# A change to a kernel

A Trainium2 kernel in raw Bass. Each change is traced through the code before it is run; then its result is given, and at the end why.

## The inputs

From the reference program:

~~~python
kernel_name = 'mk_macaron_d2_jaxref_r8_62f761'
~~~

The reference program's inputs, by name, type and shape:

~~~text
L0_attn_x: float32 [4, 512, 128]
L0_attn_qkv_w: float32 [3072, 128]
L0_attn_out_w: float32 [128, 1024]
L0_attn_bias_p: float32 [16, 1, 1]
L0_attn_bias_a: float32 [16, 1, 1]
L0_attn_rope_freqs: float32 [32]
L0_ffn_gate_w: float32 [32, 128]
L0_ffn_gate_b: float32 [32]
L0_ffn_w1: float32 [32, 129, 512]
L0_ffn_w2: float32 [32, 513, 128]
L1_attn_Wq: float32 [128, 128]
L1_attn_Wk: float32 [128, 128]
L1_attn_Wv: float32 [128, 128]
L1_attn_Wo: float32 [128, 128]
L1_ffn_w_gate: float32 [352, 128]
L1_ffn_w_up: float32 [352, 128]
L1_ffn_w_down: float32 [128, 352]
~~~

## The kernel

This version passes the check below. Parts that the changes do not touch are left out, as marked.

~~~python
import math
from contextlib import ExitStack
import numpy as np
import concourse.bass as bass
from concourse import mybir
F32 = mybir.dt.float32
I32 = mybir.dt.int32
F32R = mybir.dt.float32r
ALU = mybir.AluOpType
ACT = mybir.ActivationFunctionType
AX = mybir.AxisListType
P = 128
B, S, D = 4, 512, 128
NT = B * S // P
TB = S // P
# ... lines 16 to 22 left out
BIG = 3.0e38
SLOPES = [2.0 ** (-0.5 * (h + 1)) for h in range(16)]
def at(e, sem, value):
    if isinstance(value, int) and value <= 0:
        return
    e.wait_ge(sem, value)
class Chain:
    def __init__(self, e, sem):
        self.e, self.sem, self.n = e, sem, 0
    def __call__(self, ins):
        ins.then_inc(self.sem, 1)
        self.n += 1
        self.e.wait_ge(self.sem, self.n)
def build(nc, a, out, stop=99):
    ctx = ExitStack()
    with ctx:
        def sb(name, shape, dt=F32):
            return ctx.enter_context(nc.sbuf_tensor(name, shape, dt))
        def sem(name):
            return ctx.enter_context(nc.semaphore(name))
        x = sb("x", [P, NT, D])
        xn = sb("xn", [P, NT, D])
        xT = sb("xT", [P, NT * P])
        wgu = sb("wgu", [P, 2 * I4])
        wd = sb("wd", [P, 3, D])
        ident = sb("ident", [P, P])
# ... lines 49 to 54 left out
        gat = sb("gat", [P, 4, S])
        prob, rest = gat[:, 0, :], gat[:, 1, :]
        CT = gat[:, 2, :].rearrange("p (t m) -> p t m", t=TB)
# ... lines 58 to 63 left out
        cosT = sb("cosT", [P, S])
        sinT = sb("sinT", [P, S])
# ... lines 66 to 70 left out
        qkscale = sb("qkscale", [P, 2])
        hmask = sb("hmask", [P, 16])
        hmask4 = sb("hmask4", [P, 4])
        st = sb("st", [P, NT, 6])
        mv = sb("mv", [P, NT, 2])
        std = sb("std", [P, NT])
        rstd = sb("rstd", [P, NT])
# ... lines 78 to 84 left out
        PS = ctx.enter_context(nc.psum_tensor("PS", [P, 8, 512], F32))
# ... lines 86 to 95 left out
        PT0 = own(phase2, "PT0", [P, 2, 2, 4, S])
        T0 = own(phase2, "T0", [P, 2, 896])
        LNB = own(phase2, "LNB", [P, 2, 896])
        kcs = own(phase2, "kcs", [P, 2, S])
        QS0 = own(phase2, "QS0", [P, 2, 2, S], F32R)
        KH0 = own(phase2, "KH0", [P, 2, 2, S], F32R)
        KL0 = own(phase2, "KL0", [P, 2, 2, S], F32R)
        xflat = xn[:, :, :].rearrange("p t d -> p (t d)")
        SS0 = xflat[:, 0:2 * S].rearrange("p (r s) -> p r s", r=2)
        RB0 = xflat[:, 2 * S:3 * S].rearrange("p (t m) -> p t m", t=4)
        V0 = gat[:, 0, :].rearrange("p (k m) -> p k m", k=4)
        COSP = (xflat[:, 3 * S:4 * S], kcs[:, 0, :])
# ... lines 108 to 114 left out
        PT1 = own(phase1, "PT1", [P, 2, 4, 4, S])
        QK1 = own(phase1, "QK1", [P, 2, 2, B * S])
        V1 = own(phase1, "V1", [P, NT, D])
        Q4 = own(phase1, "Q4", [P, 2, S])
        K4 = own(phase1, "K4", [P, 2, S], F32R)
        QP1 = own(phase1, "QP1", [P, 2, 4, S], F32R)
        VS1 = own(phase1, "VS1", [P, 2, 4, 4, 32])
        D1 = own(phase1, "D1", [P, S])
        wo1 = own(phase1, "wo1", [P, 4, D])
        wqkv1 = own(phase1, "wqkv1", [P, 3, D])
        wq1, wk1, wv1 = (wqkv1[:, k, :] for k in range(3))
        SS1, RB1 = SS0, RB0
        OT1 = OT0
        phase1.close()
        q_xs, q_m, q_e = (own(phase1, n, [P, 2, 2 * I4]) for n in ("q_xs", "q_m", "q_e"))
        q_sc, q_ri = (own(phase1, n, [P, 2, 2 * I4 // BLK]) for n in ("q_sc", "q_ri"))
        f_sg, f_h = (own(phase1, n, [P, 2, 2, I4]) for n in ("f_sg", "f_h"))
        f_hq = own(phase1, "f_hq", [P, 2, 2, I4P])
        f_hT = own(phase1, "f_hT", [P, 2, 2, 3, P])
        phase1.close()
        s_bar = sem("stage_ended")
        s_dve, s_act, s_pool = sem("dve_own"), sem("act_own"), sem("pool_own")
        s_ldx, s_ldc, s_ldf = sem("x_loaded"), sem("constants_loaded"), sem("fp4_weights_loaded")
        s_ldg = sem("gate_loaded")
# ... lines 139 to 145 stand in the diff
        s_h, s_hg, s_htp, s_hT = sem("hidden_in_psum"), sem("hidden_ready"), sem("hiddenT_in_psum"), sem("hiddenT_ready")
        s_ops, s_oG, s_o2, s_o, s_y0, s_y0a = (sem("expert_out_in_psum"), sem("expert_out_ready"), sem("out_sorted_in_psum"),
                                               sem("out_sorted_ready"), sem("moe_y_in_psum"), sem("moe_y_added"))
        s_wq, s_wtp, s_wcp = sem("fp4_weights_quantised"), sem("fp4_weights_in_psum"), sem("fp4_weights_ready")
        s_trig, s_trg = sem("angles_ready"), sem("trig_ready")
        s_q1, s_q2 = sem("quant_scaled"), sem("quant_ready")
        s_gu, s_sg, s_hm, s_tph, s_hqT, s_dn, s_fa = (sem("gate_up_in_psum"), sem("silu_ready"), sem("h_ready"), sem("hqT_in_psum"),
                                                      sem("hqT_ready"), sem("down_in_psum"), sem("down_added"))
        s_eps, s_pad,  s_wo1z, s_d1 = (sem("eps_ready"), sem("pads_zeroed"), sem("wo1_zeroed"),
                                            sem("key_minus_query_ready"))
        s_out = sem("out_stored")
        block = ctx.enter_context(nc.Block())
# ... lines 158 to 194 stand in the diff
                e.wait_ge(s_xT, 4 * l + b + 1)
                last = e.matmul(PS[32 * b:32 * b + 32, 4, :], gwT[:, :], xT[:, b * S:(b + 1) * S], start=True, stop=True)
            last.then_inc(s_lg, 1)
            e.wait_ge(s_C, r + 1)
            for t in range(TB):
                last = e.transpose(PS[:, 5, t * P:(t + 1) * P], prob[:, t * P:(t + 1) * P], ident[:, :])
            last.then_inc(s_ctp, 1)
            e.wait_ge(s_CT, r + 1)
            for b in range(B):
                for t in range(TB):
                    last = e.matmul(PS[:, 6, b * P:(b + 1) * P], xn[:, TB * b + t, :], CT[:, t, :],
                                    start=(t == 0), stop=(t == TB - 1))
# ... lines 207 to 210 left out
            def layer1(g):
                at(e, s_hg, NG * r + g - 1)
                e.wait_ge(s_w[g], (64 if g == 0 else 32) + 16 * r)
                e.matmul(PS[:, g % 2, :], sel1[:, g, :], b1p[:, :], start=True, stop=False, skip_group_check=True)
                for j in range(EG):
                    ex = EG * g + j
                    last = e.matmul(PS[32 * j:32 * j + B, g % 2, :], mT[:, ex, :], w1_sb[:, ex, :],
                                    start=False, stop=True, skip_group_check=True)
                last.then_inc(s_h, 1)
            def hidden_t(g):
                e.wait_ge(s_hg, NG * r + g + 1)
                at(e, s_hT, NG * r + g - 1)
                for c in range(NC1):
                    last = e.transpose(PS[:, 2 + g % 2, c * P:(c + 1) * P], hsb[:, g % 2, c::NC1], ident[:, :])
                last.then_inc(s_htp, 1)
            def layer2(g):
                e.wait_ge(s_hT, NG * r + g + 1)
                at(e, s_oG, NG * r + g - 1)
                e.matmul(PS[:, 4 + g % 2, 0:D], sel1[:, g, :], b2p[:, :], start=True, stop=False, skip_group_check=True)
                for c in range(NC1):
                    for j in range(EG):
                        last = e.matmul(PS[32 * j:32 * j + B, 4 + g % 2, 0:D], hT[:, g % 2, c, 32 * j:32 * j + B],
                                        w2_sb[:, EG * g + j, c, :], start=False, stop=(c == NC1 - 1), skip_group_check=True)
# ... lines 234 to 236 left out
                if g + 1 < NG:
                    layer1(g + 1)
                hidden_t(g)
                if g >= 1:
                    layer2(g - 1)
            layer2(NG - 1)
            e.wait_ge(s_oG, NG * (r + 1))
            for g in range(NG):
                last = e.matmul(PS[:, 6, 0:D], selg[:, g, :], oG[:, g, :], start=(g == 0), stop=(g == NG - 1))
            last.then_inc(s_o2, 1)
            e.wait_ge(s_o, r + 1)
            for t in range(TB):
# ... lines 249 to 255 stand in the diff
            e.activation(gat[:, 2, :], PS[:, 5, :], ACT.Copy).then_inc(s_CT, 1)
            for g in range(NG):
                e.wait_ge(s_h, NG * r + g + 1)
# ... lines 259 to 265 stand in the diff
            ch(e.tensor_scalar(prob, PS[:, 4, :], gb[:, 0:1], None, ALU.add))
            e.tensor_reduce(col[:, 0:1], prob, AX.X, ALU.max, negate=True).then_inc(s_nm, 1)
            e.wait_ge(s_ex, r + 1)
            ch(e.reciprocal(col[:, 2:3], col[:, 1:2]))
            ch(e.tensor_scalar(prob, prob, col[:, 2:3], None, ALU.mult))
            ch(e.max(top[:, :], prob))
            ch(e.match_replace(rest, top[:, :], prob, 0.0))
            e.tensor_tensor(prob, prob, rest, ALU.subtract).then_inc(s_C, 1)
            e.wait_ge(s_mps, r + 1)
            for b in range(B):
                last = e.tensor_copy(mT[:, :, b], PS[:, 6, b * P + 32 * b:b * P + 32 * b + E])
            last.then_inc(s_mT, 1)
# ... lines 278 to 295 left out
            for t in range(TB):
                e.wait_ge(s_y0, TB * r + t + 1)
# ... lines 298 to 327 left out
        NH = NT // 2
# ... lines 329 to 332 left out
        def q_operands(m):
            kind, k = ORDER[m]
            if kind == "x":
                src = dst = blocks(xn[:, TB * k:TB * k + TB, :].rearrange("p t d -> p (t d)"))
                n = S
# ... lines 338 to 357 left out
        def fp4_pe(e, r, l):
            def xt(b):
                e.wait_ge(s_q2, quantised("x", b, r))
                at(e, s_xT, 4 * l + b)
                for t in range(TB):
                    last = e.transpose(PS[:, 0, t * P:(t + 1) * P], xn[:, TB * b + t, :], ident[:, :])
                last.then_inc(s_tp, 1)
            def gate_up(p):
                e.wait_ge(s_xT, 4 * l + p // 2 + 1)
                at(e, s_hm, NH * r + p)
                for k in range(2):
                    t = 2 * p + k
                    lhs = xT[:, t * P:(t + 1) * P]
# ... lines 371 to 373 left out
            def h_t(p):
                e.wait_ge(s_q2, quantised("h", p, r))
                at(e, s_hqT, NH * r + p)
                for k in range(2):
                    for c in range(3):
                        last = e.transpose(PS[:, 6 + k, c * P:(c + 1) * P], f_hq[:, p % 2, k, c * P:(c + 1) * P], ident[:, :])
                last.then_inc(s_tph, 1)
            def down(p):
                e.wait_ge(s_hqT, NH * r + p + 1)
                q = p // 2
                if p % 2 == 0:
                    at(e, s_fa, B * r + q - 1)
                    if q == 1:
                        e.wait_ge(s_xT, 4 * l + B)
                for k in range(2):
                    o = (2 * p + k) % TB * D
                    for c in range(3):
                        last = e.matmul(PS[:, 1 - q % 2, o:o + D], f_hT[:, p % 2, k, c, :], wd[:, c, :],
                                        start=(c == 0), stop=(c == 2), skip_group_check=True)
                last.then_inc(s_dn, 1)
            fp4_steps(xt, gate_up, h_t, down)
        def fp4_act(e, r, l):
            ln_act(e, l)
            def xt(b):
                e.wait_ge(s_tp, 4 * l + b + 1)
                e.activation(xT[:, b * S:(b + 1) * S], PS[:, 0, :], ACT.Copy).then_inc(s_xT, 1)
            def silu(p):
                e.wait_ge(s_gu, NH * r + p + 1)
                at(e, s_hm, NH * r + p - 1)
                e.activation(f_sg[:, p % 2, :, :], PS[:, 2:4, 0:I4], ACT.Silu).then_inc(s_sg, 1)
            def h_t(p):
                e.wait_ge(s_tph, NH * r + p + 1)
                at(e, s_dn, NH * r + p - 1)
                e.activation(f_hT[:, p % 2, :, :, :].rearrange("p k c m -> p k (c m)"), PS[:, 6:8, 0:I4P], ACT.Copy)\
                    .then_inc(s_hqT, 1)
# ... lines 409 to 415 stand in the diff
                at(e, s_q2, NQ * r + m - 1)
                quant_scale(e, ch, src, sc, ri)
                quant_magic(e, ch, src, bc(ri, nb), blocks(xs), blocks(ex.bitcast(I32)), blocks(mm)).then_inc(s_q1, 1)
            def add(q):
# ... lines 420 to 425 stand in the diff
                if kind == "x":
                    e.wait_ge(s_xn, NT * l + TB * (k + 1))
                    quant(m)
                    if k + 2 < B:
                        ln_batch(e, k + 2)
                else:
                    e.wait_ge(s_sg, NH * r + k + 1)
                    e.tensor_tensor(f_h[:, k % 2, :, :], f_sg[:, k % 2, :, :], PS[:, 4:6, 0:I4], ALU.mult).then_inc(s_hm, 1)
                    e.wait_ge(s_hm, NH * r + k + 1)
                    quant(m)
                    if k >= 4 and k % 2 == 0:
                        add(k // 2 - 2)
            add(B - 2)
            add(B - 1)
        def fp4_pool(e, ch, r):
            for m, (kind, k) in enumerate(ORDER):
                src, dst, (xs, ex, mm), (sc, ri) = q_operands(m)
                nb = sc.shape[-1]
                e.wait_ge(s_q1, NQ * r + m + 1)
                if kind == "h" and k >= 2:
                    e.wait_ge(s_tph, NH * r + k - 1)
                ch(e.tensor_tensor(xs, xs, mm, ALU.add))
                ch(e.tensor_tensor(xs, xs, mm, ALU.subtract))
                xb, scb = blocks(xs), bc(sc, nb)
                if kind == "h":
                    xb = xb.rearrange("p (t n) k -> p t n k", t=2)
                    scb = sc.rearrange("p (t n) -> p t n", t=2).unsqueeze(3).broadcast_to([P, 2, nb // 2, BLK])
                e.tensor_tensor(dst, xb, scb, ALU.mult).then_inc(s_q2, 1)
        BOTH = ("scores_in_psum", "scores_ready", "exp_ready", "recip_ready", "recip_spread", "probsT_in_psum",
                "probsT_ready", "rsum_in_psum", "rsum_ready", "v_ready", "out_in_psum", "outT_ready", "y_in_psum", "y_added")
# ... lines 456 to 462 stand in the diff
        names = {(w, n): sem(f"a{w}_{n}") for w in (0, 1) for n in BOTH + ONLY[w]}
        def att_params(w):
            HB = 2 if w == 0 else 4
            width = (lambda qt: S) if w == 0 else (lambda qt: P * (qt + 1))
            return HB, 4 * HB, width, (8 if w == 0 else 4)
        PV_AT, RSUMS_AT, RSUMS_COPY_AT = ((3, 4, 5, 6), (3, 5, 7, 9)), (5, 10), (6, 11)
        OUT_AT, OUT_LAG, Y_AT, Y_LAG, ADD_AT = (0, 12), (2, 1), (1, 14), (2, 1), (3, 15)
        S_BANKS = ((0, 1, 0, 1, 0, 1, 0, 1), (0, 1, 4, 5) * 4)
        T_LAG, EVAC_LAG = 1, 2
        def bank_last(w, u):
            banks = S_BANKS[w]
            return next(d for d in range(1, len(banks) + 1) if banks[(u - d) % len(banks)] == banks[u])
        def g_(w, n):
            return names[(w, n)]
        PT, SS, PP, RB, OT = (PT0, PT1), (SS0, SS1), (PP0, PP1), (RB0, RB1), (OT0, OT1)
        def att_pe(e, w):
            HB, NU, width, NI = att_params(w)
            def scores(n, b, u):
                U = n * NU + u
                at(e, g_(w, "scores_ready"), U - bank_last(w, u) + 1)
                if u == 0:
# ... lines 484 to 486 left out
                    else:
                        e.wait_ge(g_(1, "q_masked"), (n + 1) * 4)
# ... lines 489 to 499 left out
            def proj(n, b, k):
# ... lines 501 to 505 left out
                e.matmul(PS[:, 4 + k, :], wqkv[:, k, :], xT[:, b * S:(b + 1) * S], start=True, stop=True)\
                    .then_inc(g_(0, QK[k] + "_in_psum"), 1)
            def v_proj(n, b, q_before):
# ... lines 509 to 511 left out
                for t in range(TB):
                    last = e.matmul(PS[:, 4, t * P:(t + 1) * P], xT[:, b * S + t * P:b * S + (t + 1) * P],
                                    wqkv[:, 2, :], start=True, stop=True, skip_group_check=True)
                last.then_inc(g_(0, "v_in_psum"), 1)
            def probs_t(n, u):
# ... lines 517 to 520 left out
                for k in range(nk):
                    last = e.transpose(PS[:, 2 + u % 2, k * P:(k + 1) * P], PP[w][:, u % 4, k * P:(k + 1) * P], ident[:, :])
                last.then_inc(g_(w, "probsT_in_psum"), 1)
            def pv(n, b, k):
# ... lines 525 to 530 left out
                for h in range(HB):
                    lhs = V0[:, k, M * h:M * h + M] if w == 0 else VS1[:, b % 2, k, h, :]
                    last = e.matmul(PS[M * h:M * h + M, 6, q0:S], lhs, PT[w][:, b % 2, h, k, q0:S],
                                    start=(k == 0), stop=(k == 3), skip_group_check=True)
                if k == 3:
                    last.then_inc(g_(w, "out_in_psum"), 1)
            def rsums(n):
                e.wait_ge(g_(w, "recip_spread"), n + 1)
                at(e, g_(w, "y_added"), n)
                for t in range(TB):
                    last = e.transpose(PS[:, 7, t * P:(t + 1) * P], RB[w][:, t, :], ident[:, :])
                last.then_inc(g_(w, "rsum_in_psum"), 1)
            def y(n, i, b):
# ... lines 544 to 548 left out
                for t in range(TB):
                    last = e.matmul(PS[:, 7, t * P:(t + 1) * P], OT[w][:, t * P:(t + 1) * P], rhs,
                                    start=True, stop=True, skip_group_check=True)
                last.then_inc(g_(w, "y_in_psum"), 1)
            def body(i):
                for b in range(B):
                    n = i * B + b
                    first = isinstance(i, int) and n == 0
                    last_block = isinstance(i, int) and n == B * NI - 1
                    for u in range(NU):
# ... lines 559 to 562 left out
                        if w == 0:
                            ahead = not (isinstance(i, int) and n + 2 >= B * NI)
                            if u in (0, 2) and ahead:
                                proj(n + 2, (b + 2) % B, 1 if u == 0 else 0)
                            if u == 7:
                                v_proj(n, b, n + 2 if ahead else B * NI - 1)
                        if not first:
                            if u in PV_AT[w]:
                                pv(n - 1, (b - 1) % B, PV_AT[w].index(u))
                            if u == RSUMS_AT[w]:
                                rsums(n - 1)
                        if u == Y_AT[w] and not (isinstance(i, int) and n < Y_LAG[w]):
                            y(n - Y_LAG[w], i if b >= Y_LAG[w] else i - 1, (b - Y_LAG[w]) % B)
                        if u >= T_LAG:
                            probs_t(n, u - T_LAG)
# ... lines 578 to 600 stand in the diff
            body(0)
            with e.Fori(1, NI - 1) as i:
                body(i)
            body(NI - 1)
            for u in range(NU - T_LAG, NU):
                probs_t(B * NI - 1, u)
            if Y_LAG[w] == 2:
                y(B * NI - 2, NI - 1, B - 2)
            for k in range(4):
                pv(B * NI - 1, B - 1, k)
            rsums(B * NI - 1)
            y(B * NI - 1, NI - 1, B - 1)
        def att_act(e, w):
            HB, NU, width, NI = att_params(w)
            def exps(n, u):
# ... lines 616 to 619 left out
                e.activation(PP[w][:, u % 4, 0:wd_], SS[w][:, u % 2, 0:wd_], ACT.Exp, bias=nmax[:, u % 4:u % 4 + 1],
                             scale=-1.0, accum_out=sums[:, u % 4:u % 4 + 1]).then_inc(g_(w, "exp_ready"), 1)
            def evac(n, b, u):
# ... lines 623 to 628 left out
                e.activation(PT[w][:, b % 2, h, 0:nk, qt * P:(qt + 1) * P],
                             PS[:, 2 + u % 2, 0:nk * P].rearrange("p (k m) -> p k m", k=nk), ACT.Copy)\
                    .then_inc(g_(w, "probsT_ready"), 1)
            def rsums(n):
                e.wait_ge(g_(w, "rsum_in_psum"), n + 1)
                at(e, g_(w, "outT_ready"), n)
                e.activation(RS, PS[:, 7, :], ACT.Copy).then_inc(g_(w, "rsum_ready"), 1)
            def v_copy(n):
                at(e, g_(0, "out_in_psum"), n)
                e.wait_ge(g_(0, "v_in_psum"), n + 1)
                e.activation(V0[:, :, :].rearrange("p k m -> p (k m)"), PS[:, 4, :], ACT.Copy).then_inc(g_(0, "v_ready"), 1)
            def high(n, k):
# ... lines 641 to 644 left out
                e.activation(HIGH[k].bitcast(F32R), COSP[k], ACT.Copy).then_inc(g_(0, QK[k] + "_high"), 1)
            def logs(i):
                e.wait_ge(g_(w, "slopes_picked"), i + 1)
                at(e, g_(w, "table_ready"), i)
                for h in range(2):
                    e.activation(LNB[:, h, :], dist[:, :], ACT.Ln, bias=1.0, scale=pa[:, h:h + 1]).then_inc(g_(w, "log_ready"), 1)
            def body(i):
                for b in range(B):
                    n = i * B + b
                    first = isinstance(i, int) and n == 0
                    last_block = isinstance(i, int) and n == B * NI - 1
                    for u in range(NU):
                        exps(n, u)
                        if u >= EVAC_LAG:
                            evac(n, b, u - EVAC_LAG)
                        elif not first:
                            evac(n - 1, b - 1, NU + u - EVAC_LAG)
                        if u == RSUMS_COPY_AT[w] and not first:
                            rsums(n - 1)
                        if w == 0:
                            if u == 0 and not first:
                                v_copy(n - 1)
                            if u in (5, 7) and not (isinstance(i, int) and n + 2 >= B * NI):
                                high(n + 2, 1 if u == 5 else 0)
# ... lines 669 to 688 stand in the diff
                body(i)
            body(NI - 1)
            n = B * NI - 1
            for u in range(NU - EVAC_LAG, NU):
                evac(n, B - 1, u)
            if w == 0:
                v_copy(n)
            rsums(n)
        def att_dve(e, ch, w):
            HB, NU, width, NI = att_params(w)
            def add_max(n, b, u):
                h, qt = u // 4, u % 4
                wd_ = width(qt)
                u0 = 384 - P * qt
                if w == 0:
                    bias, scale = T0[:, h, u0:u0 + wd_], -0.125
                else:
                    bias, scale = D1[:, u0:u0 + wd_], -SLOPES[4 * b + h]
                e.tensor_tensor_reduce(SS[w][:, u % 2, 0:wd_], PS[:, S_BANKS[w][u], 0:wd_], bias,
                                       scale=scale, scalar=BIG, op0=ALU.add, op1=ALU.min,
# ... lines 709 to 734 left out
                else:
                    e.wait_ge(g_(0, QK[k] + "_rotated"), n + 1)
                    e.tensor_tensor(COSP[k], COSP[k], SINP[k], ALU.add).then_inc(g_(0, QK[k] + "_ready"), 1)
            def mask(n, i, b):
                e.wait_ge(s_st1[b % 2], (i * 2 + b // 2) * 128 + 128)
                at(e, g_(w, "scores_in_psum"), (n - 1) * NU)
                for h in range(4):
                    e.tensor_scalar(QP1[:, b % 2, h, :], Q4[:, b % 2, :], hmask4[:, h:h + 1], None, ALU.mult)\
                        .then_inc(g_(1, "q_masked"), 1)
            def add_y(n, i, b):
                e.wait_ge(g_(w, "y_in_psum"), n + 1)
                at(e, g_(w, "y_added"), n)
# ... lines 747 to 752 stand in the diff
                e.tensor_copy(pa[:, 2:4], pcol[:, bass.ds(j, 2)]).then_inc(g_(w, "slopes_picked"), 1)
            def table(i):
                at(e, g_(w, "scores_ready"), i * (B * NU))
                e.wait_ge(g_(w, "log_ready"), 2 * i + 2)
                e.wait_ge(g_(w, "slopes_picked"), i + 1)
                e.tensor_scalar(T0[:, 0, :], LNB[:, 0, :], pa[:, 2:3], None, ALU.mult)
                e.tensor_scalar(T0[:, 1, :], LNB[:, 1, :], pa[:, 3:4], None, ALU.mult).then_inc(g_(w, "table_ready"), 1)
                e.wait_ge(g_(w, "table_ready"), i + 1)
            def body(i):
                for b in range(B):
                    n = i * B + b
                    first = isinstance(i, int) and n == 0
                    last_block = isinstance(i, int) and n == B * NI - 1
                    for u in range(NU):
                        if w == 0 and b == 0 and u == 0:
                            table(i)
                        step(n, b, u, first)
                        if w == 0 and not (isinstance(i, int) and n + 2 >= B * NI):
                            for k, part in {2: ((1, 0), (1, 1), (1, 2)), 3: ((1, 3),), 4: ((0, 0), (0, 1)),
                                            5: ((0, 2),), 6: ((0, 3),)}.get(u, ()):
                                rope(n + 2, k, part)
                        if w == 1 and u == NU - 5 and not last_block:
                            mask(n + 1, i if b < B - 1 else i + 1, (b + 1) % B)
                        if u == OUT_AT[w] and not (isinstance(i, int) and n < OUT_LAG[w]):
                            out_t(n - OUT_LAG[w])
                        if u == ADD_AT[w] and not (isinstance(i, int) and n < Y_LAG[w]):
                            add_y(n - Y_LAG[w], i if b >= Y_LAG[w] else i - 1, (b - Y_LAG[w]) % B)
                        if w == 0 and b == 0 and u == 7 and not (isinstance(i, int) and i == NI - 1):
# ... lines 781 to 796 stand in the diff
                body(i)
            body(NI - 1)
            n = B * NI - 1
            for u in (NU - 2, NU - 1):
                e.wait_ge(g_(w, "exp_ready"), n * NU + u + 1)
                recip(n, u, B - 1)
            if Y_LAG[w] == 2:
                out_t(n - 1)
                add_y(n - 1, NI - 1, B - 2)
            out_t(n)
            add_y(n, NI - 1, B - 1)
        def att_pool(e, ch, w):
            HB, NU, width, NI = att_params(w)
            def low(n, k):
                e.wait_ge(g_(0, QK[k] + "_high"), n + 1)
                e.tensor_tensor(SINP[k], COSP[k], HIGH[k], ALU.subtract).then_inc(g_(0, QK[k] + "_low"), 1)
            def v_part(n, i, b):
                e.tensor_copy(VS1[:, b % 2, :, :, 0:8],
                              V1[:, bass.ds(i * TB, TB), 32 * b:32 * b + 32].rearrange("p k (j d) -> p k j d", j=4))\
                    .then_inc(g_(w, "v_ready"), 1)
            def spread(n, b):
                e.wait_ge(g_(w, "recip_ready"), (n + 1) * NU)
                at(e, g_(w, "rsum_in_psum"), n)
                shape = [P, TB, HB, P // HB]
                e.tensor_tensor(RB[w][:, :, :].rearrange("p t (h m) -> p t h m", h=HB),
                                rsum[:, b % 2, 0:NU].rearrange("p (h t) -> p t h", t=TB).unsqueeze(3).broadcast_to(shape),
                                one[:, 0:1].unsqueeze(2).unsqueeze(3).broadcast_to(shape), ALU.mult).then_inc(g_(w, "recip_spread"), 1)
            def body(i):
                for b in range(B):
                    n = i * B + b
                    last_block = isinstance(i, int) and n == B * NI - 1
                    if not (isinstance(i, int) and n == 0):
# ... lines 829 to 833 left out
                    if w == 0 and not (isinstance(i, int) and n + 2 >= B * NI):
                        low(n + 2, 1)
                        low(n + 2, 0)
                    if last_block:
                        spread(n, b)
            if w == 1:
                ch(e.memset(VS1[:, :, :, :, :], 0.0))
                e.wait_ge(g_(1, "all_v_ready"), B)
                v_part(0, 0, 0)
            else:
                for n in range(2):
                    for k in (1, 0):
                        low(n, k)
            body(0)
            with e.Fori(1, NI - 1) as i:
                body(i)
            body(NI - 1)
        def att0_sp(e):
            NU, NB = 8, 4 * 8
            def weights(i, k):
                src = a["wqkv"][i, :, :] if isinstance(i, int) else a["wqkv"][bass.ds(i, 1), :, :].rearrange("a p m -> (a p) m")
# ... lines 855 to 857 left out
                else:
                    at(e, g_(0, "v_in_psum"), i * 4)
                    e.dma_start(wqkv[:, 2, :], src[:, 2 * P:]).then_inc(g_(0, "v_weights_loaded"), 16)
            def stacks(n, b, k):
                r = b % 2
                for part, src in ((0, HIGH[k]), (1, SINP[k])):
                    e.wait_ge(g_(0, QK[k] + ("_high", "_low")[part]), n + 1)
                    for h in range(2):
                        if k == 0:
                            p0 = 64 * part
                            e.dma_start(QS0[p0:p0 + 64, r, h, :].bitcast(F32), src[h::2, :]).then_inc(g_(0, "q_stacked"), 16)
                        else:
                            dst = (KH0, KL0)[part]
                            for c in (0, 64):
                                e.dma_start(dst[c:c + 64, r, h, :].bitcast(F32), src[h::2, :]).then_inc(g_(0, "k_stacked"), 16)
            def body(i, last):
                for b in range(B):
                    n = i * B + b
                    if b == 0 and not (isinstance(i, int) and i == 0):
# ... lines 877 to 879 left out
                    if not (last and b >= 2):
                        stacks(n + 2, b, 1)
                        stacks(n + 2, b, 0)
            weights(0, 0)
            weights(0, 1)
            for n in range(2):
                for k in (1, 0):
                    stacks(n, n, k)
# ... lines 888 to 890 left out
            body(7, True)
        def att1_sp(e):
            def stacks(n, i, b):
                r = b % 2
                at(e, g_(1, "scores_in_psum"), (n - 1) * 16)
                for k, dst in enumerate((Q4, K4)):
                    for c in range(4):
                        part = c % 2 if k == 0 else c // 2
                        src = QK1[32 * b:32 * b + 32, k, part, bass.ds(i * S, S)]
                        d_ = dst[32 * c:32 * c + 32, r, :]
                        e.dma_start(d_.bitcast(F32) if k else d_, src).then_inc(s_st1[r], 16)
            def body(i, last):
# ... lines 903 to 910 stand in the diff
            body(3, True)
        def selectors(e, ch):
            ch(e.memset(sel1[:, :, :], 0.0))
            e.tensor_copy(sel1[0:E, :, :].rearrange("p g (j b) -> p (g j) b", b=32),
                          ident[0:E, 0:E].unsqueeze(2).broadcast_to([E, E, 32])).then_inc(s_con, 1)
            ch(e.memset(selg[:, :, :], 0.0))
            src = ident[:, :].rearrange("p (j b) -> p b j", b=32)[:, 0:B, :]
            for g in range(NG):
                last = e.tensor_copy(selg[:, g, :].rearrange("p (b e) -> p b e", b=B)[:, :, EG * g:EG * g + EG], src)
            last.then_inc(s_con, 1)
        def consts_pool(e, ch):
            ch(e.memset(ident[:, :], 0.0))
            e.affine_select(out=ident[:, :], in_=ident[:, :], compare_op=ALU.not_equal, fill=1.0, base=0,
# ... lines 924 to 926 left out
            ch(e.iota(cosT[:, :], [[1, S]], base=0, channel_multiplier=0, allow_small_or_imprecise_dtypes=True))
# ... lines 928 to 976 left out
        def prep_pe(e):
            for half in range(2):
                for j in range(4):
# ... lines 980 to 982 left out
                    last = e.transpose(PS[:, 7, j * GR:(j + 1) * GR], wraw[0:GR, 4 * half + j, :], ident[0:GR, 0:GR])
# ... lines 984 to 986 left out
            for c in range(3):
                last = e.transpose(PS[:, 7, c * P:(c + 1) * P], wdraw_p[:, c * P:(c + 1) * P], ident[:, :])
            last.then_inc(s_wtp, 1)
        @block.sync
        def _(sp):
# ... lines 992 to 999 left out
            sp.dma_start(qkscale[:, :], a["qkscale"]).then_inc(s_ldc, 16)
# ... lines 1001 to 1022 left out
            sp.dma_start(wq1, a["Wq"]).then_inc(s_ld1, 16)
            sp.dma_start(wk1, a["Wk"]).then_inc(s_ld1, 16)
            sp.dma_start(wv1, a["Wv"]).then_inc(s_ld1, 16)
# ... lines 1026 to 1033 left out
        def _(pool):
# ... lines 1035 to 1040 left out
            att_pool(pool, ch, 0)
            barrier(pool, 2)
            selectors(pool, ch)
            barrier(pool, 3)
            fp4_pool(pool, ch, 0)
            barrier(pool, 4)
            pool.memset(wo1[:, :, :], 0.0).then_inc(s_wo1z, 1)
            ch(pool.iota(D1[:, :], [[1, S]], base=-384, channel_multiplier=-1, allow_small_or_imprecise_dtypes=True))
            pool.affine_select(out=D1[:, :], in_=D1[:, :], compare_op=ALU.is_ge, fill=-1e30, base=384,
                               pattern=[[-1, S]], channel_multiplier=1).then_inc(s_d1, 1)
            att_pool(pool, ch, 1)
            barrier(pool, 5)
            fp4_pool(pool, ch, 1)
# ... lines 1054 to 1060 stand in the diff
            act.activation(gat[:, 2, :], PS[:, 5, :], ACT.Copy).then_inc(s_CT, 1)
            prep_act(act)
            act.wait_ge(s_wcp, 3)
            for g in range(NG):
                act.wait_ge(s_h, g + 1)
                at(act, s_htp, g - 1)
                act.activation(hsb[:, g % 2, :], PS[:, g % 2, :], ACT.Gelu).then_inc(s_hg, 1)
        @block.scalar
        def _(act):
            act.wait_ge(s_eps, 2)
# ... lines 1071 to 1077 stand in the diff
            barrier(act, 3)
# ... lines 1079 to 1085 stand in the diff
            barrier(act, 6)
        @block.tensor
        def _(pe):
# ... lines 1089 to 1096 stand in the diff
            moe_pe(pe, 1, 2)
# ... lines 1098 to 1105 stand in the diff
            barrier(pe, 6)
        @block.vector
        def _(dve):
            ch = Chain(dve, s_dve)
            dve.memset(b1p[:, :], 0.0).then_inc(s_pad, 1)
            dve.memset(b2p[:, :], 0.0).then_inc(s_pad, 1)
            dve.memset(wdraw_p[:, I4:], 0.0).then_inc(s_pad, 1)
            dve.wait_ge(s_pad, 3)
            dve.wait_ge(s_ldx, 16)
            def prep():
                dve.wait_ge(s_ldf, 32)
# ... lines 1117 to 1131 stand in the diff
            barrier(dve, 6)
_OUT = (B, S, D)
def kernel(**inputs):
    import numpy as _np
    import concourse.bacc as _bacc
    from concourse import mybir as _mybir
    from concourse.bass_utils import run_bass_kernel_spmd as _run
    t = {k: _np.asarray(v) for k, v in inputs.items()}
    qkv = t["L0_attn_qkv_w"].reshape(3, 8, 2, 2, 32, D)
    qk = qkv[:2].transpose(1, 5, 0, 3, 4, 2).reshape(8, D, 2 * P)
    v = qkv[2].transpose(0, 4, 1, 2, 3).reshape(8, D, P)
    qkscale = _np.array([[1.0 / (math.sqrt(8.0) * SLOPES[p // 8]), 1.0] for p in range(P)], _np.float32)
    arrays = {
        "x": t["L0_attn_x"],
        "wqkv": _np.concatenate([qk, v], axis=2),
# ... lines 1147 to 1152 left out
        "qkscale": qkscale,
# ... lines 1154 to 1161 left out
~~~

## The check

Each version is built for the chip and then run in the instruction-level simulator with its race detector on. The run must end, and the outputs must be finite and agree with the reference within bounds. A version can fail by a data race, a semaphore race, a deadlock, NaN or inf, wrong values, a read of memory that it has not written, or a refusal by the build. The simulator fills memory that was never written with NaN and refuses most reads of bytes that still belong to an earlier tile.

## Change 1, to the kernel above

~~~diff
--- before.py
+++ after.py
@@ -139,7 +139,7 @@
         s_w = [sem(f"expert_weights{g}_loaded") for g in range(NG)]
         s_ld1 = sem("attn1_weights_loaded")
         s_con = sem("pool_constants_ready")
-        s_ln, s_std, s_xn = sem("variance_ready"), sem("std_ready"), sem("xn_ready")
+        s_st, s_ln, s_std, s_xn = sem("stats_ready"), sem("variance_ready"), sem("std_ready"), sem("xn_ready")
         s_tp, s_xT = sem("xT_in_psum"), sem("xT_ready")
         s_lg, s_nm, s_ex, s_C = sem("logits_ready"), sem("logit_max_ready"), sem("logit_exp_ready"), sem("C_ready")
         s_ctp, s_CT, s_mps, s_mT = sem("CT_in_psum"), sem("CT_ready"), sem("merged_in_psum"), sem("merged_ready")
@@ -158,37 +158,38 @@
         def barrier(e, k):
             e.drain().then_inc(s_bar, 1)
             e.wait_ge(s_bar, 5 * k)
-        def ln_dve(e, ch, l, stats_only=False):
-            for t in range(NT):
+        LATE = (B - 1,)
+        def ln_stats(e, b):
+            for t in range(TB * b, TB * b + TB):
                 last = e.bn_stats(st[:, t, :], x[:, t, :])
-            ch(last)
+            last.then_inc(s_st, 1)
+        def ln_scale(e, ch, l, batches=range(B)):
+            for b in batches:
+                ln_stats(e, b)
+            e.wait_ge(s_st, B * (l + 1))
             for t in range(NT):
                 last = e.bn_aggr(mv[:, t, :], st[:, t, :])
             last.then_inc(s_ln, 1)
             e.wait_ge(s_std, l + 1)
             ch(e.reciprocal(rstd[:, :], std[:, :]))
-            if not stats_only:
-                for b in range(B):
-                    ln_batch(e, b)
         def ln_batch(e, b):
             for t in range(TB * b, TB * b + TB):
                 e.tensor_scalar(xn[:, t, :], x[:, t, :], mv[:, t, 0:1], rstd[:, t:t + 1], ALU.subtract, ALU.mult).then_inc(s_xn, 1)
         def ln_act(e, l):
             e.wait_ge(s_ln, l + 1)
             e.activation(std[:, :], mv[:, :, 1], ACT.Sqrt, bias=eps[:, 0:1]).then_inc(s_std, 1)
-        def xt_pe(e, l, ready):
+        def xt_pe(e, l, c):
+            e.wait_ge(s_xn, NT * l + TB * (c + 1))
+            at(e, s_xT, 4 * l + c - 1)
+            for t in range(TB):
+                last = e.transpose(PS[:, c % 2, t * P:(t + 1) * P], xn[:, TB * c + t, :], ident[:, :])
+            last.then_inc(s_tp, 1)
+        def xt_act(e, l, c):
+            e.wait_ge(s_tp, 4 * l + c + 1)
+            e.activation(xT[:, c * S:(c + 1) * S], PS[:, c % 2, :], ACT.Copy).then_inc(s_xT, 1)
+        def moe_pe(e, r, l):
             for c in range(B):
-                ready(c)
-                at(e, s_xT, 4 * l + c - 1)
-                for t in range(TB):
-                    last = e.transpose(PS[:, c % 2, t * P:(t + 1) * P], xn[:, TB * c + t, :], ident[:, :])
-                last.then_inc(s_tp, 1)
-        def xt_act(e, l):
-            for c in range(B):
-                e.wait_ge(s_tp, 4 * l + c + 1)
-                e.activation(xT[:, c * S:(c + 1) * S], PS[:, c % 2, :], ACT.Copy).then_inc(s_xT, 1)
-        def moe_pe(e, r, l):
-            xt_pe(e, l, lambda c: e.wait_ge(s_xn, NT * l + TB * (c + 1)))
+                xt_pe(e, l, c)
             if r == 0:
                 e.wait_ge(s_ldg, 16 * 5)
             for b in range(B):
@@ -249,7 +250,8 @@
                 e.matmul(PS[:, t, :], prob[:, t * P:(t + 1) * P], oM, start=True, stop=True).then_inc(s_y0, 1)
         def moe_act(e, r, l):
             ln_act(e, l)
-            xt_act(e, l)
+            for c in range(B):
+                xt_act(e, l, c)
             e.wait_ge(s_nm, r + 1)
             e.activation(prob, prob, ACT.Exp, bias=col[:, 0:1], accum_out=col[:, 1:2]).then_inc(s_ex, 1)
             e.wait_ge(s_ctp, r + 1)
@@ -259,7 +261,9 @@
                 at(e, s_htp, NG * r + g - 1)
                 e.activation(hsb[:, g % 2, :], PS[:, g % 2, :], ACT.Gelu).then_inc(s_hg, 1)
         def moe_dve(e, ch, r, l, after_c=None):
-            ln_dve(e, ch, l)
+            ln_scale(e, ch, l, range(B) if l == 0 else LATE)
+            for b in range(B):
+                ln_batch(e, b)
             if r == 0:
                 e.wait_ge(s_ldg, 16 * 5)
             e.wait_ge(s_lg, r + 1)
@@ -409,7 +413,7 @@
             fp4_steps(xt, silu, h_t, lambda p: None)
         def fp4_dve(e, ch, r, l):
             ch(e.memset(f_hq[:, :, :, I4:I4P], 0.0))
-            ln_dve(e, ch, l, stats_only=True)
+            ln_scale(e, ch, l, range(B) if l == 3 else LATE)
             def quant(m):
                 src, dst, (xs, ex, mm), (sc, ri) = q_operands(m)
                 nb = sc.shape[-1]
@@ -420,6 +424,9 @@
                 e.wait_ge(s_dn, NH * r + 2 * (q + 1))
                 xv = x[:, TB * q:TB * q + TB, :].rearrange("p t d -> p (t d)")
                 e.scalar_tensor_tensor(xv, PS[:, 1 - q % 2, :], 0.5, xv, ALU.mult, ALU.add).then_inc(s_fa, 1)
+                if q not in LATE and l < 5:
+                    e.wait_ge(s_fa, B * r + q + 1)
+                    ln_stats(e, q)
             ln_batch(e, 0)
             ln_batch(e, 1)
             for m, (kind, k) in enumerate(ORDER):
@@ -456,7 +463,7 @@
         ONLY = (("q_in_psum", "k_in_psum", "v_in_psum", "q_rotated", "k_rotated", "q_ready", "k_ready", "q_high", "k_high",
                  "q_low", "k_low", "q_stacked", "k_stacked", "table_ready", "log_ready", "slopes_picked",
                  "qk_weights_loaded", "v_weights_loaded"),
-                ("proj_in_psum", "all_v_ready", "high_ready", "low_ready", "q_masked"))
+                ("proj_in_psum", "v_in_psum", "all_v_ready", "high_ready", "low_ready", "q_masked"))
         QK = ("q", "k")
         STACKED = (4 * 16, 8 * 16)
         s_st1 = [sem(f"a1_stacks{r}_loaded") for r in range(2)]
@@ -578,23 +585,35 @@
                         elif not first:
                             probs_t(n - 1, NU + u - T_LAG)
             if w == 0:
+                for c in range(2):
+                    xt_pe(e, 1, c)
                 for n in range(2):
+                    e.wait_ge(s_xT, 4 + n + 1)
                     for k in (1, 0):
                         proj(n, n, k)
+                    xt_pe(e, 1, n + 2)
+                e.wait_ge(s_xT, 4 + B)
             else:
+                def qk(b):
+                    e.wait_ge(s_xT, 4 * 4 + b + 1)
+                    at(e, g_(1, "low_ready"), 2 * (b - 1))
+                    for k, wt in enumerate((wq1, wk1)):
+                        e.matmul(PS[:, 4 + 2 * (b % 2) + k, :], wt, xT[:, b * S:(b + 1) * S], start=True, stop=True)\
+                            .then_inc(g_(1, "proj_in_psum"), 1)
+                def v(b):
+                    at(e, g_(1, "all_v_ready"), b - 1)
+                    for t in range(TB):
+                        last = e.matmul(PS[:, 2 + b % 2, t * P:(t + 1) * P], xT[:, b * S + t * P:b * S + (t + 1) * P],
+                                        wv1, start=True, stop=True, skip_group_check=True)
+                    last.then_inc(g_(1, "v_in_psum"), 1)
+                xt_pe(e, 4, 0)
                 e.wait_ge(s_ld1, 16 * 7)
                 for b in range(B):
-                    for k, wt in enumerate((wq1, wk1)):
-                        at(e, g_(1, "low_ready"), 2 * (b - 1) + k + 1)
-                        e.matmul(PS[:, 4 + k, :], wt, xT[:, b * S:(b + 1) * S], start=True, stop=True)\
-                            .then_inc(g_(1, "proj_in_psum"), 1)
-                for b in range(B):
-                    e.wait_ge(g_(1, "low_ready"), 2 * B)
-                    at(e, g_(1, "all_v_ready"), b - 1)
-                    for t in range(TB):
-                        last = e.matmul(PS[:, 4 + b % 2, t * P:(t + 1) * P], xT[:, b * S + t * P:b * S + (t + 1) * P],
-                                        wv1, start=True, stop=True, skip_group_check=True)
-                    last.then_inc(g_(1, "proj_in_psum"), 1)
+                    if b + 1 < B:
+                        xt_pe(e, 4, b + 1)
+                    qk(b)
+                    v(b)
+                e.wait_ge(g_(1, "low_ready"), 2 * B)
                 e.wait_ge(g_(1, "all_v_ready"), B)
             scores(0, 0, 0)
             scores(0, 0, 1)
@@ -669,20 +688,23 @@
                             if b == 1 and u == 3 and not (isinstance(i, int) and i == NI - 1):
                                 logs(i + 1)
             if w == 0:
+                for c in range(B):
+                    xt_act(e, 1, c)
                 logs(0)
                 for n in range(2):
                     for k in (1, 0):
                         high(n, k)
             else:
+                xt_act(e, 4, 0)
                 for b in range(B):
+                    if b + 1 < B:
+                        xt_act(e, 4, b + 1)
                     for k in range(2):
                         e.wait_ge(g_(1, "proj_in_psum"), 2 * b + k + 1)
-                        e.activation(QK1[:, k, 0, b * S:(b + 1) * S].bitcast(F32R), PS[:, 4 + k, :], ACT.Copy,
-                                     scale=qkscale[:, k:k + 1])\
-                            .then_inc(g_(1, "high_ready"), 1)
-                for b in range(B):
-                    e.wait_ge(g_(1, "proj_in_psum"), 2 * B + b + 1)
-                    e.activation(V1[:, TB * b:TB * b + TB, :].rearrange("p t m -> p (t m)"), PS[:, 4 + b % 2, :], ACT.Copy)\
+                        e.activation(QK1[:, k, 0, b * S:(b + 1) * S].bitcast(F32R), PS[:, 4 + 2 * (b % 2) + k, :], ACT.Copy,
+                                     scale=qkscale[:, k:k + 1]).then_inc(g_(1, "high_ready"), 1)
+                    e.wait_ge(g_(1, "v_in_psum"), b + 1)
+                    e.activation(V1[:, TB * b:TB * b + TB, :].rearrange("p t m -> p (t m)"), PS[:, 2 + b % 2, :], ACT.Copy)\
                         .then_inc(g_(1, "all_v_ready"), 1)
             body(0)
             with e.Fori(1, NI - 1) as i:
@@ -747,6 +769,11 @@
                 xv = x[:, TB * b:TB * b + TB, :] if w == 0 else x[:, bass.ds(i * TB, TB), :]
                 xv = xv.rearrange("p t d -> p (t d)")
                 e.tensor_tensor(xv, PS[:, 7, :], xv, ALU.add).then_inc(g_(w, "y_added"), 1)
+                done = b if w == 0 else i
+                if isinstance(i, int) and i == NI - 1 and (w == 0 or b == B - 1):
+                    if done not in LATE:
+                        e.wait_ge(g_(w, "y_added"), n + 1)
+                        ln_stats(e, done)
             def pick(i):
                 j = 2 * i
                 e.tensor_copy(pa[:, 0:2], acol[:, bass.ds(j, 2)])
@@ -781,16 +808,28 @@
                             pick(i + 1)
             if w == 0:
                 pick(0)
+                ln_batch(e, 0)
+                ln_batch(e, 1)
                 for n in range(2):
                     for k in (1, 0):
                         for part in range(4):
                             rope(n, k, part)
+                    if n == 0:
+                        ln_batch(e, 2)
+                        ln_batch(e, 3)
             else:
-                for b in range(B):
+                def low(b):
                     for k in range(2):
                         e.wait_ge(g_(1, "high_ready"), 2 * b + k + 1)
-                        e.scalar_tensor_tensor(QK1[:, k, 1, b * S:(b + 1) * S], PS[:, 4 + k, :], qkscale[:, k:k + 1],
+                        e.scalar_tensor_tensor(QK1[:, k, 1, b * S:(b + 1) * S], PS[:, 4 + 2 * (b % 2) + k, :], qkscale[:, k:k + 1],
                                                QK1[:, k, 0, b * S:(b + 1) * S], ALU.mult, ALU.subtract).then_inc(g_(1, "low_ready"), 1)
+                ln_batch(e, 0)
+                ln_batch(e, 1)
+                for b in range(B):
+                    low(b)
+                    if b + 2 < B:
+                        ln_batch(e, b + 2)
+                e.wait_ge(s_d1, 1)
                 mask(0, 0, 0)
             body(0)
             with e.Fori(1, NI - 1) as i:
@@ -903,8 +942,9 @@
                 for b in range(B):
                     if not (last and b == B - 1):
                         stacks(i * B + b + 1, i if b < B - 1 else i + 1, (b + 1) % B)
+            e.wait_ge(g_(1, "low_ready"), 2)
+            stacks(0, 0, 0)
             e.wait_ge(g_(1, "low_ready"), 2 * B)
-            stacks(0, 0, 0)
             body(0, False)
             with e.Fori(1, 3) as i:
                 body(i, False)
@@ -1054,7 +1094,8 @@
             barrier(pool, 6)
         def moe_act_first(act):
             ln_act(act, 0)
-            xt_act(act, 0)
+            for c in range(B):
+                xt_act(act, 0, c)
             act.wait_ge(s_nm, 1)
             act.activation(prob, prob, ACT.Exp, bias=col[:, 0:1], accum_out=col[:, 1:2]).then_inc(s_ex, 1)
             act.wait_ge(s_ctp, 1)
@@ -1071,7 +1112,6 @@
             moe_act_first(act)
             barrier(act, 1)
             ln_act(act, 1)
-            xt_act(act, 1)
             att_act(act, 0)
             barrier(act, 2)
             moe_act(act, 1, 2)
@@ -1079,7 +1119,6 @@
             fp4_act(act, 0, 3)
             barrier(act, 4)
             ln_act(act, 4)
-            xt_act(act, 4)
             att_act(act, 1)
             barrier(act, 5)
             fp4_act(act, 1, 5)
@@ -1089,8 +1128,6 @@
             pe.wait_ge(s_con, 1)
             moe_pe(pe, 0, 0, )
             barrier(pe, 1)
-            xt_pe(pe, 1, lambda c: pe.wait_ge(s_xn, NT + TB * (c + 1)))
-            pe.wait_ge(s_xT, 8)
             att_pe(pe, 0)
             barrier(pe, 2)
             pe.wait_ge(s_con, 7)
@@ -1098,8 +1135,6 @@
             barrier(pe, 3)
             fp4_pe(pe, 0, 3)
             barrier(pe, 4)
-            xt_pe(pe, 4, lambda c: pe.wait_ge(s_xn, 4 * NT + TB * (c + 1)))
-            pe.wait_ge(s_xT, 20)
             att_pe(pe, 1)
             barrier(pe, 5)
             fp4_pe(pe, 1, 5)
@@ -1117,15 +1152,14 @@
                 prep_dve(dve, ch)
             moe_dve(dve, ch, 0, 0, prep)
             barrier(dve, 1)
-            ln_dve(dve, ch, 1)
+            ln_scale(dve, ch, 1)
             att_dve(dve, ch, 0)
             barrier(dve, 2)
             moe_dve(dve, ch, 1, 2)
             barrier(dve, 3)
             fp4_dve(dve, ch, 0, 3)
             barrier(dve, 4)
-            ln_dve(dve, ch, 4)
-            dve.wait_ge(s_d1, 1)
+            ln_scale(dve, ch, 4, LATE)
             att_dve(dve, ch, 1)
             barrier(dve, 5)
             fp4_dve(dve, ch, 1, 5)
~~~

### Trace

1. The diff in order.
 - Adds `s_st`.
 - Splits `ln_dve` into `ln_stats` and `ln_scale`, with `LATE = (3,)`; these touch `st`, `mv`, `rstd`.
 - `xt_pe`/`xt_act` become per batch (banks 0 and 1, `s_tp`, `s_xT`).
 - `moe_pe`, `moe_act`, `moe_dve` follow.
 - `fp4_dve` calls `ln_scale(... range(B) if l == 3 else LATE)`, and its `add` takes stats for q 0..2 when `l < 5`.
 - `ONLY[1]` gains `v_in_psum`.
 - `att_pe` interleaves transposes with projections; in att1 the q/k banks are 4..7 and the v banks 2, 3.
 - `att_act` and `att_dve` follow, and `wait_ge(s_d1, 1)` moves into `att_dve`.
 - `add_y` takes stats under a condition.
 - `att1_sp` issues its first stacks after `low_ready` 2.
 - The top-level blocks are rewired.

2. Projection banks in att1. `qk(b)` writes banks 4 + 2*(b%2) + k. For b = 2 the wait is `low_ready` >= 2, which is both lows of batch 0, the last readers of banks 4 and 5. ACT read them earlier, since `low` waits on `high_ready`. For b = 3 the wait is 4, covering banks 6 and 7. `v(2)` writes bank 2 after `all_v_ready` >= 1. No two engines are unordered on a bank here.

3. Does the att1 prologue cycle?
 - DVE: ln 0, ln 1, low 0, ln 2, low 1, ln 3, low 2, low 3.
 - PE: xt 0, xt 1, qk 0, v 0, xt 2, qk 1, and so on.
 - ACT: xt 0, xt 1, high 0, v 0, xt 2, and so on.
 - xt 2 needs ln 2, which follows low 0, which needs high 0, which needs qk 0, all earlier in their queues. The last trip, xt 3, needs ln 3 after low 1, which needs qk 1, before xt 3 on PE. It runs through.

4. First stacks in att1: `stacks(0, 0, 0)` reads `QK1` columns of batch 0, both parts. `low_ready` >= 2 covers the low parts and, through DVE's wait, the high parts. The remaining stacks wait for 8. This closes.

5. The att0 prologue.
 - PE: xt 0, xt 1, proj 0, xt 2, proj 1, xt 3.
 - DVE: ln 0, ln 1, rope(0), ln 2, ln 3, rope(1).
 - xt 2 needs `s_xn` >= 16 + 12, after rope(0), which needs proj 0, already issued. proj 1's added wait is `s_xT` >= 6. No cycle appears in the printed lines; the inner waits of `proj` and `rope` are left out.
 - Does the later ln touch rope's buffers? `COSP = (xflat[:, 3 * S:4 * S], kcs[:, 0, :])`, and `xflat` is `xn` flattened, so COSP[0] is exactly `xn` batch 3. rope(0, 0) ends with `e.tensor_tensor(COSP[k], COSP[k], SINP[k], ALU.add)`, and `ln_batch(e, 3)` then overwrites those bytes.
 - ACT's `high(0, 0)` comes after `xt_act(e, 1, 3)`, hence after PE's wait on `s_xn`, hence after the overwrite. The read is ordered, so no race arises from that pair, but q of n = 0 becomes the normalised batch 3. This is finite and wrong, and is only seen when outputs are compared.
 - Could rope(1, 0) write COSP[0] while xt 3 reads it? rope's waits are left out, so nothing is concluded there.

6. Now `s_st`. `ln_scale` waits `e.wait_ge(s_st, B * (l + 1))`, and `ln_stats` gives one increment per batch, on the last of four bn_stats. The needed totals are 4, 8, 12, 16, 20, 24 for l = 0..5.
 - l = 0: `moe_dve` passes `range(B)`, total 4, needed 4.
 - l = 1: `ln_scale(dve, ch, 1)` uses the default four batches, total 8.

7. l = 2 has LATE only, so att0 must supply three. `add_y` asks for integer `i == NI - 1` with NI = 8.
 - In body(7) with lag 2, b = 0 and 1 call it with i = 6: none. b = 2 and 3 call it with (7, 0) and (7, 1): two increments, to 10.
 - The tail calls (7, 2): 11. The call (7, 3) is in LATE.
 - Then `moe_dve(…, 1, 2)` adds batch 3: 12, needed 12. Each takes its stats after `wait_ge(y_added, n + 1)`, so the same-engine read-after-write is covered; the Trainium skill's VectorE page warns that the pipeline drain alone does not make that safe.

8. l = 3 takes the full range: 16. In fp4 r = 0, `add(0)`, `add(1)` and `add(2)` each reach `ln_stats` since l = 3 < 5: 19. Then `ln_scale(dve, ch, 4, LATE)` gives 20, needed 20. This balances.

9. l = 5: `fp4_dve(dve, ch, 1, 5)` passes LATE, since l is not 3, so att1 must supply three, for batches 0, 1 and 2. With w = 1, `done = i`, NI = 4, and the condition is `isinstance(i, int) and i == NI - 1 and (w == 0 or b == B - 1)`, then `done not in LATE`.
 - body(0): integer i is 0, not 3: none.
 - Fori over 1 and 2: i is not an int inside. The b = 0 call passes `i - 1`, built from the loop value, so it is also not an int: none.
 - body(3): b = 0 calls with i = 2 and b = 3; 2 is not 3, none. b = 1..3 call with i = 3 and b = 0..2; b is not B - 1, none.
 - Tail: `add_y(n, NI - 1, B - 1)` has i = 3, b = 3, passing the outer test, but done = 3 is in LATE: none.
 So att1 adds zero.

10. Is there another source for the three? `s_st` is a new name, incremented only in `ln_stats`, whose callers are `ln_scale`, fp4's `add` and `add_y`. The `add` of l = 5 comes after the wait, and `l < 5` excludes it anyway. Left-out lines are untouched by the diff and cannot name it. At fp4 r = 1 the count is 20 + 1 = 21 against 24.

11. Consequence: DVE stops at `wait_ge(s_st, 24)` before bn_aggr, so `s_ln` never reaches 6. ACT waits in `ln_act(e, 5)`, PE waits on `s_q2`, Pool on `s_q1`, and none of these reaches barrier 6. This holds on every schedule.

12. Weighing: the overwrite of COSP[0] would give wrong values, but outputs are never compared because the run cannot end. A race report earlier is possible only through the unseen rope waits. The forecast is a hang at the normalisation of the last fp4 stage, 21 increments short of 24.

Verdict before the run: it deadlocks (chance of passing: 2 in 100).

### Result

The version failed with a data race.

~~~text
RaceCondition: Single-core race (core 0)
WRITE(xn) without proper synchronization with prior op WRITE(xn) which is DVE instruction #238, but this WRITE is only synchronized with DVE instructions through #237.
Prior Instruction I-8046 : DVE TensorTensor wait:S[a0_q_rotated]>=1 out=[dt.float32@xn_set+1536:[[2048, 128], [1, 512]]] in=[dt.float32@xn_set+1536:[[2048, 128], [1, 512]], dt.float32@gat_set+1536:[[2048, 128], [1, 512]]] op=AluOpType.add  update:S[a0_q_ready]++1
Current Instruction I-8051 : DVE TensorScalarPtr out=[dt.float32@xn_set+1536:[[2048, 128], [1, 128]]] in=[dt.float32@x_set+1536:[[2048, 128], [1, 128]], dt.float32@mv_set+24:[[32, 128], [1, 1]], dt.float32@rstd_set+12:[[16, 128], [1, 1]]] op0=AluOpType.subtract reverse0=False op1=AluOpType.mult reverse1=False apply_transpose=False is_tensor_scalar_addr=False is_scalar_tensor_tensor=False is_tensor_tensor_scan=False negate_second_output=False  update:S[xn_ready]++1
~~~

## Trying a fix

Step 5 found the overwrite: I-8046 is `rope(0, 0, 3)` writing `COSP[0]`, and I-8051 is `ln_batch(e, 3)` at the same `xn` offset 1536. The query rope must follow the transpose of batch 3. Step 9's missing three `s_st` counts are mended too.

~~~diff
--- before.py
+++ after.py
@@ -588,10 +588,12 @@
                 for c in range(2):
                     xt_pe(e, 1, c)
-                for n in range(2):
-                    e.wait_ge(s_xT, 4 + n + 1)
-                    for k in (1, 0):
-                        proj(n, n, k)
-                    xt_pe(e, 1, n + 2)
+                e.wait_ge(s_xT, 4 + 1)
+                proj(0, 0, 1)
+                for c in range(2, B):
+                    xt_pe(e, 1, c)
                 e.wait_ge(s_xT, 4 + B)
+                proj(0, 0, 0)
+                for k in (1, 0):
+                    proj(1, 1, k)
             else:
                 def qk(b):
@@ -770,9 +772,7 @@
                 xv = xv.rearrange("p t d -> p (t d)")
                 e.tensor_tensor(xv, PS[:, 7, :], xv, ALU.add).then_inc(g_(w, "y_added"), 1)
-                done = b if w == 0 else i
-                if isinstance(i, int) and i == NI - 1 and (w == 0 or b == B - 1):
-                    if done not in LATE:
-                        e.wait_ge(g_(w, "y_added"), n + 1)
-                        ln_stats(e, done)
+                if isinstance(i, int) and i == NI - 1 and b not in LATE:
+                    e.wait_ge(g_(w, "y_added"), n + 1)
+                    ln_stats(e, b)
             def pick(i):
                 j = 2 * i
@@ -815,7 +815,7 @@
                         for part in range(4):
                             rope(n, k, part)
-                    if n == 0:
-                        ln_batch(e, 2)
-                        ln_batch(e, 3)
+                        if n == 0 and k == 1:
+                            ln_batch(e, 2)
+                            ln_batch(e, 3)
             else:
                 def low(b):
~~~

`proj(0, 0, 0)` now follows `s_xT` >= 8, so the first query rope is ordered after both the write and the transpose of `xn` batch 3, while the key projection still overlaps. PE and DVE interleave without a cycle in printed lines. In att1 the calls (3, 0), (3, 1) and (3, 2) bring `s_st` to 23 on finished batches, and LATE gives 24. The risk is a left-out wait in `proj` or `rope`, or a later hidden race; a pass is likely. Chance of passing: 83 in 100.

The patched version passed the check.

The pass bears out both mendings together: the race is gone and the run ends. No hunk was tested alone, and the patched version was not run on a chip. The patch cures the overwrite instead of hiding it, and att1 now supplies its three counts. It gives up some overlap: the query projection of n = 0 and both projections of n = 1 now wait for `s_xT` >= 8. That the query `rope` waits for its projection rests on left-out lines.

## Why change 1 failed

Two DVE writes of the same bytes need a wait or an explicit drain between them even on one engine; that rule comes from the message. Before the change PE waited for all four batches in `s_xT` before `att_pe`. A chip would be harmed even if both writes landed in order, since `high` for q would read normalised batch 3 (not run). For the second fault: every count that `ln_scale` waits for needs a call of `ln_stats` that runs before it.

The trace in hindsight. Step 5 found the overlap and the order of the two writes, then tested ACT's read of those bytes, "so no race arises from that pair", and left open whether `rope(1, 0)` could write them under the transpose of batch 3. It never asked whether `rope`'s add had completed when `ln_batch(e, 3)` wrote. The printed `ln_batch` has no wait, and no printed DVE line between the add and `ln_batch(e, 3)` waits on `q_ready`. Step 7 had itself cited a same-engine read-after-write as unsafe without a wait. That warning covers read-after-write; the write-write rule here is the checker's.

Step 5 is therefore false that the overwrite is only seen when outputs are compared, and step 12 that an earlier race could come only from unseen `rope` waits. It ranked a hang in the last fp4 stage above a fault in the first attention stage.

The hang of steps 9 to 11 recounts correctly, 21 against 24, but was not reached. Step 12 misstates that count as "21 increments short of 24": it stands at 21, three short. In the patched version `add_y` takes stats of batches 0, 1 and 2 in att1's last body, when those batches are finished, which gives 24 with LATE.

To carry over. When a change moves writes of a buffer past writes to an alias of it, check first that no later read still needs the bytes that are overwritten, since a wait between the two writes would not save them. Then check each pair of overlapping writes for a completion wait, including two on the same engine, and rank faults by where the run meets them.
